# Five rotating one-hot buffers, with the first round's window sums added one half-iteration later on the Vector engine

A Trainium2 kernel in raw Bass, reviewed for correctness before it was run.

## The reference

~~~python
import numpy as np
import jax
import jax.numpy as jnp
def _softmax(x, axis=-1):
    return jax.nn.softmax(x, axis=axis)
def _gelu(x):
    return jax.nn.gelu(x, approximate=True)
def _silu(x):
    return jax.nn.silu(x)
def _sigmoid(x):
    return jax.nn.sigmoid(x)
def _layernorm(x, axis=-1, eps=1e-05):
    m = jnp.mean(x, axis=axis, keepdims=True)
    v = jnp.var(x, axis=axis, keepdims=True)
    return (x - m) / jnp.sqrt(v + eps)
def _scatter_add(tgt, idx, src, axis=0):
    return tgt.at[idx].add(src)
def _segment_sum(src, seg, n):
    return jax.ops.segment_sum(src, seg, n)
kernel_name = 'mk_gnn_resnorm_d2_gnn_r8_c708e9'
def setup_inputs(seed: int=0):
    np.random.seed(seed)
    _w = jnp.asarray
    def _rec_inputs():
        import jax
        import jax.numpy as jnp
        _gk = jax.random.key(seed)
        x = -0.0003713 + 1 * jax.random.normal(jax.random.fold_in(_gk, 1), (12500, 128), jnp.float32)
        src = jax.random.randint(jax.random.fold_in(_gk, 2), (200000,), 0, 12500, jnp.int32)
        dst = jnp.minimum((12500 * jax.random.uniform(jax.random.fold_in(_gk, 3), (200000,)) ** 2.0).astype(jnp.int32), 99999)
        _o = jnp.argsort(dst, stable=True)
        src = src[_o]
        dst = dst[_o]
        edge_attr3_1x32 = jax.random.uniform(jax.random.fold_in(_gk, 12), (200000, 1, 32), jnp.float32, 0.0, 1)
        edge_type_5 = jax.random.randint(jax.random.fold_in(_gk, 14), (200000,), 0, 5, jnp.int32)
        edge_weight1 = jax.random.uniform(jax.random.fold_in(_gk, 15), (200000, 1), jnp.float32, 0.0, 1)
        return (x, src, dst, edge_attr3_1x32, edge_type_5, edge_weight1)
    x, src, dst, edge_attr3_1x32, edge_type_5, edge_weight1 = _rec_inputs()
    def _L0_gnn_setup():
        import jax, jax.numpy as jnp
        import numpy as np
        N, E, D, T = (12500, 200000, 128, 5)
        EPS = 1e-05
        def _bn(x, gamma, beta):
            mu = jnp.mean(x, axis=0)
            var = jnp.mean((x - mu) ** 2, axis=0)
            return gamma * (x - mu) * jax.lax.rsqrt(var + EPS) + beta
        def _round(x, w, b, gamma, beta, src, dst, etype):
            h = jax.nn.relu(_bn(x, gamma, beta))
            h = jnp.einsum('nd,od->no', h, w) + b
            h3 = h.reshape(N, T, D)
            msg = h3[src, etype]
            return jax.ops.segment_sum(msg, dst, num_segments=N)
        key = jax.random.key(seed)
        ks = jax.random.split(key, 8)
        scale = 1.0 / np.sqrt(D)
        return {'features': jax.random.normal(ks[0], (N, D), dtype=jnp.float32), 'src': jax.random.randint(ks[1], (E,), 0, N, dtype=jnp.int32), 'dst': jax.random.randint(ks[2], (E,), 0, N, dtype=jnp.int32), 'etype': jax.random.randint(ks[3], (E,), 0, T, dtype=jnp.int32), 'w1': jax.random.normal(ks[4], (T * D, D), dtype=jnp.float32) * scale, 'b1': jnp.zeros((T * D,), dtype=jnp.float32), 'g1': jnp.ones((D,), dtype=jnp.float32), 'be1': jnp.zeros((D,), dtype=jnp.float32), 'w2': jax.random.normal(ks[5], (T * D, D), dtype=jnp.float32) * scale, 'b2': jnp.zeros((T * D,), dtype=jnp.float32), 'g2': jnp.ones((D,), dtype=jnp.float32), 'be2': jnp.zeros((D,), dtype=jnp.float32)}
    _L0_gnn_all = _L0_gnn_setup()
    _L0_gnn_in = {k: v for k, v in _L0_gnn_all.items() if k in ('w1', 'b1', 'g1', 'be1', 'w2', 'b2', 'g2', 'be2')}
    del _L0_gnn_all
    def _L1_gnn_setup():
        import jax, jax.numpy as jnp
        import numpy as np
        LOG2 = 0.6931471805599453
        def ssp(x):
            return jax.nn.softplus(x) - LOG2
        N_ATOMS = 12500
        N_PAIRS = 200000
        F_ATOM = 128
        F_FILT = 128
        N_RBF = 32
        key = jax.random.key(seed)
        ks = jax.random.split(key, 12)
        s = lambda k, fan_in, shape: jax.random.normal(k, shape, dtype=jnp.float32) / np.sqrt(fan_in)
        return {'x': jax.random.normal(ks[0], (N_ATOMS, F_ATOM), dtype=jnp.float32), 'pairlist': jax.random.randint(ks[1], (2, N_PAIRS), 0, N_ATOMS), 'f_ij': jax.random.uniform(ks[2], (N_PAIRS, 1, N_RBF), dtype=jnp.float32), 'f_ij_cutoff': jax.random.uniform(ks[3], (N_PAIRS, 1), dtype=jnp.float32), 'W_in': s(ks[4], F_ATOM, (F_ATOM, F_FILT)), 'Wf1': s(ks[5], N_RBF, (N_RBF, F_FILT)), 'bf1': jnp.zeros((F_FILT,), dtype=jnp.float32), 'Wf2': s(ks[6], F_FILT, (F_FILT, F_FILT)), 'bf2': jnp.zeros((F_FILT,), dtype=jnp.float32), 'Wo1': s(ks[7], F_FILT, (F_FILT, F_ATOM)), 'bo1': jnp.zeros((F_ATOM,), dtype=jnp.float32), 'Wo2': s(ks[8], F_ATOM, (F_ATOM, F_ATOM)), 'bo2': jnp.zeros((F_ATOM,), dtype=jnp.float32)}
    _L1_gnn_all = _L1_gnn_setup()
    _L1_gnn_in = {k: v for k, v in _L1_gnn_all.items() if k in ('W_in', 'Wf1', 'bf1', 'Wf2', 'bf2', 'Wo1', 'bo1', 'Wo2', 'bo2')}
    del _L1_gnn_all
    return {'x': x, 'src': src, 'dst': dst, 'edge_attr3_1x32': edge_attr3_1x32, 'edge_type_5': edge_type_5, 'edge_weight1': edge_weight1, 'L0_gnn_w1': _L0_gnn_in['w1'], 'L0_gnn_b1': _L0_gnn_in['b1'], 'L0_gnn_g1': _L0_gnn_in['g1'], 'L0_gnn_be1': _L0_gnn_in['be1'], 'L0_gnn_w2': _L0_gnn_in['w2'], 'L0_gnn_b2': _L0_gnn_in['b2'], 'L0_gnn_g2': _L0_gnn_in['g2'], 'L0_gnn_be2': _L0_gnn_in['be2'], 'L1_gnn_W_in': _L1_gnn_in['W_in'], 'L1_gnn_Wf1': _L1_gnn_in['Wf1'], 'L1_gnn_bf1': _L1_gnn_in['bf1'], 'L1_gnn_Wf2': _L1_gnn_in['Wf2'], 'L1_gnn_bf2': _L1_gnn_in['bf2'], 'L1_gnn_Wo1': _L1_gnn_in['Wo1'], 'L1_gnn_bo1': _L1_gnn_in['bo1'], 'L1_gnn_Wo2': _L1_gnn_in['Wo2'], 'L1_gnn_bo2': _L1_gnn_in['bo2']}
def reference(x, src, dst, edge_attr3_1x32, edge_type_5, edge_weight1, L0_gnn_w1, L0_gnn_b1, L0_gnn_g1, L0_gnn_be1, L0_gnn_w2, L0_gnn_b2, L0_gnn_g2, L0_gnn_be2, L1_gnn_W_in, L1_gnn_Wf1, L1_gnn_bf1, L1_gnn_Wf2, L1_gnn_bf2, L1_gnn_Wo1, L1_gnn_bo1, L1_gnn_Wo2, L1_gnn_bo2):
    import jax
    import jax.numpy as jnp
    def _L0_gnn_ref(features, src, dst, etype, w1, b1, g1, be1, w2, b2, g2, be2):
        import jax, jax.numpy as jnp
        import numpy as np
        N, E, D, T = (12500, 200000, 128, 5)
        EPS = 1e-05
        def _bn(x, gamma, beta):
            mu = jnp.mean(x, axis=0)
            var = jnp.mean((x - mu) ** 2, axis=0)
            return gamma * (x - mu) * jax.lax.rsqrt(var + EPS) + beta
        def _round(x, w, b, gamma, beta, src, dst, etype):
            h = jax.nn.relu(_bn(x, gamma, beta))
            h = jnp.einsum('nd,od->no', h, w) + b
            h3 = h.reshape(N, T, D)
            msg = h3[src, etype]
            return jax.ops.segment_sum(msg, dst, num_segments=N)
        h_new = _round(features, w1, b1, g1, be1, src, dst, etype)
        h_new = _round(h_new, w2, b2, g2, be2, src, dst, etype)
        return h_new + features
    def _L1_gnn_ref(x, pairlist, f_ij, f_ij_cutoff, W_in, Wf1, bf1, Wf2, bf2, Wo1, bo1, Wo2, bo2):
        import jax, jax.numpy as jnp
        import numpy as np
        LOG2 = 0.6931471805599453
        def ssp(x):
            return jax.nn.softplus(x) - LOG2
        N_ATOMS = 12500
        N_PAIRS = 200000
        F_ATOM = 128
        F_FILT = 128
        N_RBF = 32
        idx_i, idx_j = (pairlist[0], pairlist[1])
        h = x @ W_in
        W_ij = ssp(f_ij[:, 0, :] @ Wf1 + bf1) @ Wf2 + bf2
        W_ij = W_ij * f_ij_cutoff
        x_ij = h[idx_j] * W_ij
        out = jax.ops.segment_sum(x_ij, idx_i, num_segments=x.shape[0])
        return ssp(out @ Wo1 + bo1) @ Wo2 + bo2
    edge_index = jnp.stack([src, dst])
    x = _layernorm(x + _L0_gnn_ref(x, src, dst, edge_type_5, L0_gnn_w1, L0_gnn_b1, L0_gnn_g1, L0_gnn_be1, L0_gnn_w2, L0_gnn_b2, L0_gnn_g2, L0_gnn_be2), axis=-1)
    x = _layernorm(x + _L1_gnn_ref(x, edge_index, edge_attr3_1x32, edge_weight1, L1_gnn_W_in, L1_gnn_Wf1, L1_gnn_bf1, L1_gnn_Wf2, L1_gnn_bf2, L1_gnn_Wo1, L1_gnn_bo1, L1_gnn_Wo2, L1_gnn_bo2), axis=-1)
    return x
_drawn_inputs = setup_inputs
def setup_inputs(seed=0):
    import zlib
    import numpy as np
    out = dict(_drawn_inputs(seed))
    spreads = {'L0_gnn_b1': (0.0, 0.1),
     'L0_gnn_g1': (1.0, 0.2),
     'L0_gnn_be1': (0.0, 0.1),
     'L0_gnn_b2': (0.0, 0.1),
     'L0_gnn_g2': (1.0, 0.2),
     'L0_gnn_be2': (0.0, 0.1),
     'L1_gnn_bf1': (0.0, 0.1),
     'L1_gnn_bf2': (0.0, 0.1),
     'L1_gnn_bo1': (0.0, 0.1),
     'L1_gnn_bo2': (0.0, 0.1)}
    factors = {}
    for name, (base, spread) in spreads.items():
        noise = np.random.default_rng([zlib.crc32(name.encode()), seed]).standard_normal(out[name].shape)
        drawn = base * np.exp(spread * noise) if base else spread * noise
        out[name] = jnp.asarray(drawn.astype(out[name].dtype))
    for name, factor in factors.items():
        out[name] = (out[name] * factor).astype(out[name].dtype)
    return out
~~~

## The kernel before

This version passed the check below.

Parts that the change does not touch are left out, as marked.

~~~python
import numpy as np
import concourse.bass as bass
from concourse import mybir
from contextlib import ExitStack
N, E, D, T, RBF = 12500, 200000, 128, 5, 32
EPS = 1e-5
P = 128
TD = T * D
WINDOW = 128
GROUP_TILES = 4
GROUP_EDGES = GROUP_TILES * P
HALF_TILES = 2 * GROUP_TILES
ITER_TILES = 2 * HALF_TILES
COLS_HALF = HALF_TILES * P
ITERS = -(-E // (ITER_TILES * P))
HALVES = 2 * ITERS + 2
TILES = ITERS * ITER_TILES
GATHER_SLOTS = 4
PAIRS = ITERS // 2
MSG_SLOTS = 4
MSG_COLS = 20 * 512
COLS = TILES + GATHER_SLOTS * HALF_TILES
LAST_TILES = -(-E // P) - (TILES - HALF_TILES)
GROUPS = TILES // GROUP_TILES
RANGE_PARTS = GROUPS // GROUP_TILES
BLOCKS = -(-N // P)
NPAD = BLOCKS * P
WIDE = 512
WIDE_STEPS = -(-N // WIDE)
CHUNKS = -(-NPAD // WIDE)
NBUF = CHUNKS * WIDE
X_PARTS = 5
X_COLS = N // X_PARTS
BN_CHUNK = 500
SLOTS = 6
OUT_SLOTS = 8
TRANS_ITERS = BLOCKS // SLOTS
LOOP4Y = (CHUNKS - 1) // 4
LOOP8Y = (CHUNKS - 1) // OUT_SLOTS
STORE_LAG = 5
POOL_CHUNKS = CHUNKS - 6
HIGH = BLOCKS
HOT = GROUP_TILES * HIGH
ROW = D + 16
STEP_SLOTS = 8
HOT_SLOTS = 4
PART_ENDS = (36, 68, ITERS)
PARTS = len(PART_ENDS)
PART_STARTS = (0,) + PART_ENDS[:-1]
FIRST_ITERS, LAST_START = PART_ENDS[0], PART_ENDS[PARTS - 2]
GROUPS_IN = [(end - start) * GROUP_TILES for start, end in zip(PART_STARTS, PART_ENDS)]
STEPS_IN = [g + BLOCKS - 1 for g in GROUPS_IN]
BESIDE = ITERS - FIRST_ITERS - 1
TABLE_ITERS = 10
CHUNKS_IN = CHUNKS - 1
CHUNK_ITERS = ITERS - CHUNKS_IN
RAW_ITERS = (5, 5)
RAW_TILES = max(RAW_ITERS) * ITER_TILES
RAW_TWICE = 2 * 16
TURNED = CHUNKS
RAW_BEFORE = (0, RAW_ITERS[0] * ITER_TILES)
FIRST_STEPS = BESIDE * STEP_SLOTS
STEP_STARTS = [(start - FIRST_ITERS) * STEP_SLOTS for start in PART_ENDS[:-1]] + [FIRST_STEPS]
STEPS = FIRST_STEPS + STEPS_IN[-1]
STEPS_KEPT = [end - start for start, end in zip(STEP_STARTS, STEP_STARTS[1:] + [STEPS])]
STEP_LOOPS = (STEPS_IN[-1] - 2) // STEP_SLOTS
STEP_COLS = STEPS + 7
FAR = 1.0e6
EXP_LN_SET = 6
CONSTANTS = 18
assert 0 < LAST_TILES <= GROUP_TILES
assert ITERS % 2 == 0 and all(end % 2 == 0 for end in PART_ENDS) and CHUNK_ITERS % 2 == 0
assert all(2 * n + 2 * n * ITER_TILES - RAW_TWICE + 6 <= 2 * CHUNK_ITERS for n in RAW_ITERS)
assert X_COLS * X_PARTS == N and X_COLS % BN_CHUNK == 0 and GROUPS % 4 == 0
assert all(kept >= n for kept, n in zip(STEPS_KEPT, STEPS_IN)) and FIRST_STEPS <= WIDE and TABLE_ITERS < FIRST_ITERS and HOT <= WIDE and 4 * LOOP4Y == OUT_SLOTS * LOOP8Y == CHUNKS - 1
def gnn_program(nc, dram, out):
    f32, bf16, i32, i16, u8 = mybir.dt.float32, mybir.dt.bfloat16, mybir.dt.int32, mybir.dt.int16, mybir.dt.uint8
    ALU, ACT, AX = mybir.AluOpType, mybir.ActivationFunctionType, mybir.AxisListType
    ds = bass.ds
    ctx = ExitStack()
    with ctx:
        def sb(name, shape, dt=f32):
            return ctx.enter_context(nc.sbuf_tensor(name, shape, dt))
        def pb(name, shape):
            return ctx.enter_context(nc.psum_tensor(name, shape, f32))
        def sem(name):
            return ctx.enter_context(nc.semaphore(name))
        table = [nc.dram_tensor(f"messages_{i}", (NPAD, TD), f32).ap() for i in range(2)]
        node_rows = nc.dram_tensor("node_rows", (NPAD, D), f32).ap()
        htable = nc.dram_tensor("h_in", (NBUF, D), f32).ap()
        x1_rows = nc.dram_tensor("x1_rows", (CHUNKS * P, WIDE), f32).ap()
        sorted_rows = nc.dram_tensor("sorted_rows", (TILES * P, ROW), f32).ap()
        dst_rows = nc.dram_tensor("dst_rows", (RANGE_PARTS + 1, 4 * GROUP_EDGES), i16).ap()
        base_dram = nc.dram_tensor("group_base", (RANGE_PARTS, 4), i32).ap()
        span_dram = nc.dram_tensor("group_span", (RANGE_PARTS, 4), i32).ap()
        buf_x = sb("buf_x", [P, NBUF])
        buf_a = sb("buf_a", [P, NBUF])
        src_idx = sb("src_idx", [P, COLS], i32)
        msg_idx = sb("msg_idx", [P, COLS], i32)
        dst_local = sb("dst_local", [P, COLS])
        cutoff = sb("cutoff", [P, COLS])
        base_row = sb("base_row", [1, GROUPS + 4], i32)
        base_bc = sb("base_bc", [P, GROUPS], i32)
        span_bc = sb("span_bc", [P, GROUPS], i32)
        flag_f = sb("flag_f", [P, 1])
        flag_i = sb("flag_i", [P, 1], i32)
        edge_rows = sb("edge_rows", [P, 2 * HALF_TILES * ROW])
        onehot = sb("onehot", [P, 2, HALF_TILES, WINDOW])
        work = sb("work", [P, 10 * WIDE])
        x_onehot = sb("x_onehot", [P, GROUP_TILES, WIDE])
        x_rem = sb("x_rem", [P, GROUP_TILES])
        h_stage = sb("h_stage", [P, 2, P])
        ones_d = sb("ones_d", [P, P])
        iota_f = sb("iota_f", [P, WIDE])
        part_i = sb("part_i", [P, 1], i32)
        part_f = sb("part_f", [P, 1])
        w_types = [sb(f"w_types_{i}", [P, TD]) for i in range(2)]
        b_types = [sb(f"b_types_{i}", [P, TD]) for i in range(2)]
        gamma = [sb(f"gamma_{i}", [P, 1]) for i in range(2)]
        beta = [sb(f"beta_{i}", [P, 1]) for i in range(2)]
        w_in = sb("w_in", [P, D])
        ident = sb("ident", [P, P])
        wf1 = sb("wf1", [2 * RBF, D])
        bf1 = sb("bf1", [P, 1])
        bf1_below = sb("bf1_below", [P, 1])
        wf2 = sb("wf2", [P, D])
        bias, filter_bias = (sb(name, [1, D]) for name in ("bias", "filter_bias"))
        bias_parts, filter_parts = (sb(name, [1, 3, D], bf16) for name in ("bias_parts", "filter_parts"))
        bias_rows, filter_rows = (sb(name, [3, D], bf16) for name in ("bias_rows", "filter_rows"))
        ones_rows = sb("ones_rows", [3, P], bf16)
# ... lines 131 to 155 left out
        gathered = [[c.rearrange("p (t n) -> p t n", t=HALF_TILES) for c in (
            edge_rows[:, 0:half_cols], edge_rows[:, half_cols:2 * half_cols],
            spare[:, at:at + half_cols], spare[:, at + half_cols:at + 2 * half_cols])]
            for spare, at in ((buf_x, RAW_ITERS[0] * ITER_TILES * P), (buf_a, RAW_ITERS[1] * ITER_TILES * P or 3 * WIDE))]
        raw_rows = [c[:, 0:RAW_TILES * P].rearrange("p (t n) -> p t n", n=P) for c in (buf_x, buf_a)]
        row_stages = [buf_a[:, i * WIDE:(i + 1) * WIDE] for i in range(6, CHUNKS)] + [
            x_onehot[:, 2, :], x_onehot[:, 3, :], work[:, 8 * WIDE:9 * WIDE], work[:, 9 * WIDE:10 * WIDE],
            edge_rows[:, 3 * WIDE + P:4 * WIDE + P], onehot[:, :, :, :].rearrange("p h t n -> p (h t n)")[:, COLS:COLS + 2 * P]]
        y_row_stage = buf_x[:, (CHUNKS - 1) * WIDE:CHUNKS * WIDE]
        masks_apart = GROUPS // T
# ... lines 166 to 169 left out
        raw_picked = work[:, 2320 + TD:2320 + 2 * TD].rearrange("p (t d) -> p t d", t=T)
        raw_hot = work[:, WIDE:WIDE + COLS_HALF].rearrange("p (t n) -> p t n", n=WINDOW)
        msg_halves = [c[:, h * HALF_TILES * ROW:(h + 1) * HALF_TILES * ROW].rearrange("p (t n) -> p t n", t=HALF_TILES)
                      for c in (edge_rows, buf_a[:, MSG_COLS:MSG_COLS + 2 * HALF_TILES * ROW]) for h in range(2)]
# ... lines 174 to 181 left out
        place_stage = work[:, SLOTS * TD + 3 * HOT:SLOTS * TD + 3 * HOT + 2 * HALF_TILES].rearrange("p (h t) -> p h t", h=2)
        x1_stage = buf_a[:, 2 * WIDE:3 * WIDE]
        rows_in = buf_a[:, 2 * WIDE:2 * WIDE + STEP_SLOTS * GROUP_TILES * ROW].rearrange("p (q t n) -> p q t n", q=STEP_SLOTS, t=GROUP_TILES)
        x_in, squares, centred = (work[:, i * WIDE:(i + 1) * WIDE] for i in range(3))
        square_sum, sd, rstd = (buf_a[:, NPAD + 8 * i:NPAD + 4 + 8 * i] for i in range(3))
        h_rows = buf_a[:, 8 * WIDE:9 * WIDE]
        y_rows = [c[:, i * WIDE:(i + 1) * WIDE] for c in (edge_rows, onehot[:, :, :, :].rearrange("p h t n -> p (h t n)"))
                  for i in range(4)]
        dst_bc = buf_a[:, 0:COLS_HALF].bitcast(i16).rearrange("p (h n) -> p h n", h=2)
        h_win = buf_a[:, 7168:7680].rearrange("p (h j n) -> p h j n", h=2, j=2)
        x_dst = buf_a[:, 7680:8192]
        x_h = buf_a[:, 5632:5632 + P]
        places = msg_idx
        f_sb = buf_a[0:2 * RBF, 16 * WIDE:16 * WIDE + 2 * GROUP_EDGES].rearrange("p (h n) -> p h n", h=2)
        spread = onehot[:, :, :, :].rearrange("p h t n -> p h (t n)")
        step_hot = [work[:, i * WIDE:(i + 1) * WIDE].rearrange("p (t n) -> p t n", t=GROUP_TILES) for i in (2, 3, 8, 9)]
        window_at = dst_local[:, 0:STEP_COLS]
        step_group = dst_local[0:1, STEP_COLS:2 * STEP_COLS].bitcast(i32)
        step_column = src_high[0:1, 0:2 * STEP_COLS].bitcast(i32)
        x1_in = buf_a[:, 12 * WIDE:16 * WIDE].rearrange("p (q n) -> p q n", q=4)
        spare_hots = [x_onehot[:, 2 * i:2 * i + 2, :].rearrange("p a (t n) -> p (a t) n", n=WINDOW) for i in range(2)]
        hots = [onehot[:, 0], onehot[:, 1]] + spare_hots
        dst_groups = buf_a[0:RANGE_PARTS, 0:4 * GROUP_EDGES].bitcast(i32).rearrange("p (g n) -> p g n", g=4)
        dst_short = buf_a[0:RANGE_PARTS, 4 * GROUP_EDGES:6 * GROUP_EDGES].bitcast(i16)
        dst_tiles = onehot[:, :, :, :].rearrange("p h t n -> p (h t n)")[:, 0:COLS].bitcast(i32)
        src_split = onehot[:, :, :, :].rearrange("p h t n -> p (h t n)")[:, 0:COLS].bitcast(i32)
        type_tiles = edge_rows[:, 0:COLS].bitcast(i32)
        block_counts = [x_onehot[:, i, 0:HOT] for i in range(2)] + [onehot[:, :, :, :].rearrange("p h t n -> p (h t n)")[:, 0:HOT]]
        block_ends, end_column = x_onehot[:, 2, 0:HOT], x_onehot[:, 3, 0:HIGH]
        step_reached = x_onehot[:, 3, HIGH:HIGH + (STEPS + 2) // 2].bitcast(bf16)
        iota_i = x_onehot[:, 0, :].bitcast(i32)
        range_f = x_onehot[0:RANGE_PARTS, 1, 0:8].rearrange("p (a g) -> p a g", a=2)
        range_i = x_onehot[0:RANGE_PARTS, 1, 8:16].bitcast(i32).rearrange("p (a g) -> p a g", a=2)
        off_f = x_onehot[0:RANGE_PARTS, 1, 16:24].rearrange("p (a g) -> p a g", a=2)
        limits = x_onehot[0:RANGE_PARTS, 1, 24:27]
        banks = pb("banks", [P, 8 * WIDE])
        ps_a = [banks[:, 2 * i * WIDE:2 * (i + 1) * WIDE] for i in range(3)]
        ps_b = [banks[:, (4 + i) * WIDE:(5 + i) * WIDE] for i in range(4)]
        ps_z = [ps_a[0][:, j * WIDE:(j + 1) * WIDE] for j in range(2)]
        ps_w = [ps_a[1][:, j * WIDE:(j + 1) * WIDE] for j in range(2)]
        sum_banks = 2 * (ps_b[3], ps_a[0][:, WIDE:2 * WIDE])
        ps_sums = [[bank[:, j * WINDOW:(j + 1) * WINDOW] for j in range(2)] for bank in sum_banks]
        lanes = ps_a[2][:, 0:2 * HOT].rearrange("p (j n) -> p j n", j=2)
        ps_extra = ps_b[2]
        ps_node_rows = ps_w
        ps_raw, ps_raw_turned = ps_a[1][:, 0:TD], ps_a[0][:, 0:P]
        raw_biased = ps_raw.rearrange("p (t d) -> p t d", t=T)
        ps_raw_sums = [ps_b[2][:, (2 + j) * WINDOW:(3 + j) * WINDOW] for j in range(2)]
        ps_counts = [bank[:, 0:HOT] for bank in ps_b[2:4] + [ps_a[0][:, WIDE:2 * WIDE]]]
        ps_before = [bank[:, 0:HOT] for bank in ps_b[0:2] + [ps_a[0][:, 0:WIDE]]]
# ... lines 232 to 235 left out
        ps_mean, ps_hrows, ps_xrows = ps_w[0], ps_w[1], ps_b[2]
        ps_iota = ps_a[2][:, 2 * HOT:2 * HOT + WINDOW]
        ps_step_iota = ps_b[3][:, WIDE - P:WIDE]
        ps_part = ps_b[3][:, WIDE - P - 1:WIDE - P]
# ... lines 240 to 250 left out
        s_clear = sem("acc_cleared")
        s_gather = [[sem(f"gathered_{h}_{j}") for j in range(2)] for h in range(GATHER_SLOTS)]
        s_onehot = [sem(f"onehot_ready_{i}") for i in range(2)]
        s_agg = [sem(f"agg_ready_{i}") for i in range(2)]
# ... lines 255 to 293 left out
        SUMS = 8
        AHEAD = 3
        def scattered(uses):
            return uses * (16 * HALF_TILES)
        RANGE_LINKS = 14
        def rows_out(rnd, q, stores=None):
            each = len(range(q, BLOCKS, SLOTS))
            return ((each if stores is None else stores) + (1 + rnd * each)) * 16
        def first_turn(p, slot):
            return (2 * RAW_ITERS[p] - slot + GATHER_SLOTS - 1) // GATHER_SLOTS
        def gathers(p, slot, j, turn):
            missing = 0 if slot < GATHER_SLOTS - 1 else GROUP_TILES - LAST_TILES if j == 0 else GROUP_TILES
            done = (turn + (1 - first_turn(p, slot))) * GROUP_TILES - (missing if isinstance(turn, int) and turn == PAIRS - 1 else 0)
            return (done + p * ((PAIRS - first_turn(0, slot)) * GROUP_TILES - missing)) * 16
        def raw_tile(p, k):
            n = k - 2 * RAW_ITERS[p]
            if n >= RAW_TWICE:
                n = RAW_TWICE + (n - RAW_TWICE) // 2 if n % 2 == 0 else -1
            return n if 0 <= n < RAW_ITERS[p] * ITER_TILES else None
        def raw_half(p, k):
            t = raw_tile(p, k)
            return t // HALF_TILES if t is not None and t % HALF_TILES == HALF_TILES - 1 else None
# ... lines 316 to 322 left out
        def _(sp):
# ... lines 324 to 391 left out
            load_x(CHUNKS_IN)
            def load_windows(h, bases):
                for j in range(2):
                    sp.dma_start(h_win[:, h, j, :], htable[ds(bases[j], WINDOW), :]).then_inc(s_win_in[h], 16)
            def load_bases(r):
                return nc.values_load_multi_w_load_instructions(
# ... lines 398 to 493 left out
            for q in range(STEP_SLOTS):
                sp.wait_ge(s_step_in[q], 16 * len(range(q, STEPS, STEP_SLOTS)))
            for q in range(4):
                sp.wait_ge(s_x1_in[q], 16 * len(range(q, CHUNKS, 4)))
            for q in range(OUT_SLOTS):
                sp.wait_ge(s_fin_out[q], 16 * (len(range(q, CHUNKS, OUT_SLOTS)) + 1))
        @block.gpsimd
        def _(pool):
            nc.gpsimd.iota(iota_i, [[1, WIDE]], base=0, channel_multiplier=0).then_inc(s_iota, 1)
            nc.gpsimd.iota(part_i[:, :], [[0, 1]], base=0, channel_multiplier=1).then_inc(s_iota, 1)
            def gather_pass(p, source, last_wait):
                for s, v in last_wait:
                    pool.wait_ge(s, v)
                for half in range(2 * RAW_ITERS[p], 2 * ITERS):
                    h = half % GATHER_SLOTS
                    if half >= 2 * RAW_ITERS[p] + GATHER_SLOTS:
                        pool.wait_ge(s_agg[p], half + (1 - 2 * RAW_ITERS[p] - GATHER_SLOTS))
                    for t in range(LAST_TILES if half == 2 * ITERS - 1 else HALF_TILES):
                        nc.gpsimd.indirect_dma_start(
# ... lines 513 to 587 left out
        def _(act):
# ... lines 589 to 653 left out
            def convolution_step(r):
                for h in range(2):
                    k, slot = r * 2 + h, r % 2 * 2 + h
                    act.wait_ge(s_cut, k + 4)
                    if r >= 2:
                        act.wait_ge(s_scat[slot], scattered(r // 2))
                    for j in range(2):
                        act.wait_ge(s_hexp, k * 2 + (j + 1))
# ... lines 662 to 707 left out
        def _(dve):
            chain_sem, chain_at = None, 0
            def begin_chain(s, at=0):
                nonlocal chain_sem, chain_at
                chain_sem, chain_at = s, at
# ... lines 713 to 795 left out
            def message_rows(rnd):
# ... lines 797 to 804 left out
                for n in range(TRANS_ITERS * SLOTS, BLOCKS):
                    add_bias(n, n % SLOTS, n // SLOTS)
            def build_onehot(p, half, slot):
                shape = [P, HALF_TILES, WINDOW]
                nc.vector.tensor_tensor(
# ... lines 810 to 883 left out
            def step_table():
                begin_chain(s_table)
                dve.wait_ge(s_steps, PARTS)
                for i, (n, first) in enumerate(zip(STEPS_KEPT, STEP_STARTS)):
# ... lines 888 to 896 left out
                    if i < PARTS - 1:
                        link(nc.vector.memset(window_at[:, first + STEPS_IN[i]:first + n], FAR))
            def accumulate(p, acc, r, h, j, bases, slot):
                g = (r - RAW_ITERS[p]) * 4 + (2 * h + j)
                dve.wait_ge(s_agg[p], (r - RAW_ITERS[p]) * 2 + (h + 1))
                dve.wait_ge(s_acc[p], g + SUMS)
                at = acc[:, ds(bases[2 * h + j], WINDOW)]
                nc.vector.tensor_tensor(at, at, ps_sums[slot][j], ALU.add).then_inc(s_acc[p], 1)
            def beyond_window(p, acc, r, h):
                for j in range(2):
                    g = r * 4 + (2 * h + j)
# ... lines 908 to 918 left out
                    with dve.Fori(0, WIDE_STEPS) as b:
# ... lines 920 to 927 left out
                        dve.wait_ge(s_xagg[p], step + 1)
                        at = acc[:, ds(b * WIDE, WIDE)]
                        nc.vector.tensor_tensor(at, at, ps_extra[:, :], ALU.add)
                    nc.vector.drain()
            def load_bases(r):
                return nc.values_load_multi_w_load_instructions(
                    base_row[0:1, ds(r * 4, 4)], engines=[mybir.EngineType.DVE], min_val=0, max_val=N - WINDOW,
                    skip_runtime_bounds_check_because="computed as a minimum with N - WINDOW")[1]
            def y_chunk(m):
                dve.wait_ge(s_xt_in, m * 16 + 16)
# ... lines 938 to 962 left out
            def rank_half(p, it, h, i):
                k = it * 2 + h
                if p == 0:
                    count_lanes(k, h, 0, i)
                    build_high(p, it + h, 1 - h)
                    count_lanes(k, h, 1, i)
                else:
                    pair_lanes(k, h, i)
                    build_high(p, it + h, 1 - h)
# ... lines 972 to 974 left out
            def part_of(it):
                return len([end for end in PART_ENDS if it >= end])
            def ranked_with(p, k):
                raw = 2 * RAW_ITERS[p]
                n = k - raw
                first = n + min(n // HALF_TILES, raw)
                return range(first, first + 1 + (n % HALF_TILES == HALF_TILES - 1 and n // HALF_TILES < raw))
            def bias_raw(p, t):
                n = RAW_BEFORE[p] + t
# ... lines 984 to 1000 left out
            def onehot_raw(p, half):
                n = RAW_BEFORE[p] // HALF_TILES + half
                if n:
                    dve.wait_ge(s_raw_agg, n)
                shape = [P, HALF_TILES, WINDOW]
                nc.vector.tensor_tensor(
                    raw_hot, ps_iota.unsqueeze(1).broadcast_to(shape),
                    dst_local[:, half * HALF_TILES:(half + 1) * HALF_TILES].unsqueeze(2).broadcast_to(shape),
                    ALU.is_equal).then_inc(s_raw_hot, 1)
            def accumulate_raw(p, acc, half, added):
                bases = nc.values_load_multi_w_load_instructions(
                    base_row[0:1, 2 * half:2 * half + 2], engines=[mybir.EngineType.DVE], min_val=0, max_val=N - WINDOW,
                    skip_runtime_bounds_check_because="computed as a minimum with N - WINDOW")[1]
                dve.wait_ge(s_acc[p], added + SUMS)
                n = RAW_BEFORE[p] // HALF_TILES + half
                dve.wait_ge(s_raw_agg, n + 1)
                for j in range(2):
                    if n or j:
                        dve.wait_ge(s_raw_acc, 2 * n + j)
                    at = acc[:, ds(bases[j], WINDOW)]
                    nc.vector.tensor_tensor(at, at, ps_raw_sums[j], ALU.add).then_inc(s_raw_acc, 1)
                dve.wait_ge(s_raw_acc, 2 * n + 2)
            def raw_beyond(p, acc):
                for half in range(2 * RAW_ITERS[p]):
                    for t in range(half * HALF_TILES, (half + 1) * HALF_TILES):
                        bias_raw(p, t)
                        pick_raw(p, t)
                        message_raw(p, t)
                    onehot_raw(p, half)
                    rank_half(p, half // 2, half % 2, 0)
                    accumulate_raw(p, acc, half, 0)
                    beyond_window(p, acc, half // 2, half % 2)
                    if p == 1:
                        keep_places(half // 2, half % 2, half)
            def round_half(p, acc, r, u, h, i, bases, beyond):
                k = r * 2 + h
                t = None if beyond else raw_tile(p, k - 2)
                if beyond:
                    ranked = ()
                    build_onehot(p, k + 1, 1 - h)
                    rank_half(p, r, h, i)
                else:
                    ranked = ranked_with(p, k)
                    if k + AHEAD < 2 * ITERS:
                        build_onehot(p, k + AHEAD, (2 * u + h + AHEAD) % 4)
                    if t is not None:
                        bias_raw(p, t)
                    if raw_half(p, k - 2) is not None:
                        onehot_raw(p, raw_half(p, k - 2))
                    if p == 1 and k == 2 * ITERS - 1:
                        accumulate(p, acc, r, h, 0, bases, 2 * u + h)
                        last_y()
                    for m in ranked:
                        if p == 1 and m // 2 in PART_STARTS[1:] and m % 2 == 0:
                            load_lanes(PART_STARTS.index(m // 2))
                        rank_half(p, m // 2, m % 2, part_of(m // 2))
                        if p == 1 and m != ranked[-1]:
                            keep_places(m // 2, m % 2, m)
                    if t is not None:
                        pick_raw(p, t)
                closing = isinstance(r, int) and r == ITERS - 1 and h == 1
                summed = closing and p == 1 and not beyond
                if beyond:
                    beyond_window(p, acc, r, h)
                for j in range(0 if summed else 1 if closing else 2):
                    accumulate(p, acc, r, h, j, bases, 2 * u + h)
                if beyond:
                    if p == 1:
                        keep_places(r, h, k)
                else:
                    if t is not None:
                        message_raw(p, t)
                    if raw_half(p, k - 4) is not None:
                        accumulate_raw(p, acc, raw_half(p, k - 4), (k + 1 - 2 * RAW_ITERS[p]) * 2)
                    if p == 1:
                        keep_places(ranked[-1] // 2, ranked[-1] % 2, ranked[-1])
            def round_loop(p, acc, first, end, i, beyond):
                whole = end // 2 - (end == ITERS)
                for r in range(first, first + first % 2):
                    bases = load_bases(r)
                    for h in range(2):
                        round_half(p, acc, r, r % 2, h, i, bases, beyond)
                for r2 in turns(dve, (first + 1) // 2, whole, beyond):
                    for u in range(2):
                        r = r2 * 2 + u
                        bases = load_bases(r)
                        for h in range(2):
                            round_half(p, acc, r, u, h, i, bases, beyond)
                for r in range(2 * whole, end):
                    bases = load_bases(r)
                    for h in range(2):
                        round_half(p, acc, r, r % 2, h, i, bases, beyond)
            def hots_ahead(p):
                for half in range(2 * RAW_ITERS[p], 2 * RAW_ITERS[p] + AHEAD):
                    build_onehot(p, half, half % GATHER_SLOTS)
            def count_beyond():
                build_onehot(0, 2 * RAW_ITERS[0], 0)
                raw_beyond(0, buf_a)
                for i in range(PARTS):
                    round_loop(0, buf_a, max(RAW_ITERS[0], PART_STARTS[i]), PART_ENDS[i], i, True)
                dve.wait_ge(s_acc[0], GROUPS - 1 - 4 * RAW_ITERS[0] + SUMS)
                with dve.Fori(0, CHUNKS_IN) as c:
                    node_stats(1, buf_a, c)
            def count_round():
                hots_ahead(0)
                round_loop(0, buf_a, RAW_ITERS[0], CHUNK_ITERS, None, False)
                for r2 in turns(dve, CHUNK_ITERS // 2, PAIRS):
                    for u in range(2):
                        r = r2 * 2 + u
                        bases = load_bases(r)
                        dve.wait_ge(s_acc[0], (r - RAW_ITERS[0]) * 4 + SUMS)
                        node_stats(1, buf_a, r - CHUNK_ITERS)
                        for h in range(2):
                            round_half(0, buf_a, r, u, h, None, bases, False)
            def rank_beyond():
                build_onehot(1, 2 * RAW_ITERS[1], 0)
                raw_beyond(1, buf_x)
                for i in range(PARTS):
# ... lines 1119 to 1129 left out
            def chunk_step(r, u, first):
                m = r - CHUNK_ITERS
                bases = load_bases(r)
                if not first:
                    scale_rows(m - 1)
                dve.wait_ge(s_acc[1], (r - RAW_ITERS[1]) * 4 + SUMS)
                y_chunk(m)
                round_half(1, buf_x, r, u, 0, None, bases, False)
                centre(m)
                round_half(1, buf_x, r, u, 1, None, bases, False)
            def rank_round():
                hots_ahead(1)
                round_loop(1, buf_x, RAW_ITERS[1], CHUNK_ITERS, None, False)
                for u in range(2):
                    chunk_step(CHUNK_ITERS + u, u, u == 0)
                for r2 in turns(dve, CHUNK_ITERS // 2 + 1, PAIRS):
                    for u in range(2):
                        chunk_step(r2 * 2 + u, u, False)
            def round_pass(p):
                dve.wait_ge(s_clear, 2 * p + 2)
                dve.wait_ge(s_row_ready[p], BLOCKS + SLOT3)
                nc.vector.tensor_copy(ps_iota, iota_f[:, 0:WINDOW]).then_inc(s_ps_iota, 1)
                dve.wait_ge(s_ps_iota, p + 1)
                build_high(p, 0, 0)
# ... lines 1154 to 1190 left out
            def spread_beyond(r, h):
                with dve.Fori(0, 2) as j:
# ... lines 1193 to 1198 left out
                    nc.vector.drain()
                    nc.vector.scalar_tensor_tensor(out=x_dst, in0=dst, scalar=float(WINDOW), in1=x_onehot[:, 0, :],
                                                   op0=ALU.is_ge, op1=ALU.mult)
                    nc.vector.drain()
# ... lines 1203 to 1224 left out
            def add_segment(k, q, column, bank):
                dve.wait_ge(s_seg, k + (1 + STEP_SLOTS))
                dve.wait_ge(s_added, k + SLOT2)
                at = buf_x[:, ds(column, P)]
                nc.vector.tensor_tensor(at, at, ps_seg[bank], ALU.add).then_inc(s_added, 1)
            def convolution_step(r, u, uses, beyond, adding=False):
                for h in range(2):
# ... lines 1232 to 1355 left out
            for m in range((LOOP8Y - 1) * OUT_SLOTS, CHUNKS):
                q = m % OUT_SLOTS
                output_step(m, q, 16 * (m // 4 + 1), 16 * (m // OUT_SLOTS) + 16, m + 1 < CHUNKS)
                if m - 2 >= POOL_CHUNKS and m < CHUNKS - 1:
                    normalise(m - 2)
            for m in range(CHUNKS - 3, CHUNKS):
                normalise(m)
        @block.tensor
        def _(pe):
# ... lines 1365 to 1392 left out
            def transform(rnd):
                def transform_block(n, j):
                    pe.wait_ge(s_h_ready[rnd], n + 1)
                    pe.wait_ge(s_row_ready[rnd], n + 1)
                    if rnd == 1 and j in (0, 2):
                        pe.wait_ge(s_first, 2 if j == 0 else 2 * PARTS)
                    nc.tensor.matmul(ps_a[j % 3][:, 0:WIDE], h_stage[:, j % 2, :], w_types[rnd][:, 0:WIDE],
                                     start=True, stop=True)
# ... lines 1401 to 1435 left out
                        rows = rows_of(j)
                        pe.wait_ge(s_xoh[p], (k * 2 + j) * WIDE_STEPS + b + 1)
                        for t in range(GROUP_TILES):
                            last = nc.tensor.matmul(ps_extra[:, :], rows[:, t, :], x_onehot[:, t, :],
                                                    start=(t == 0), stop=(t == GROUP_TILES - 1))
                        last.then_inc(s_xagg[p], 1)
            def raw_beyond(p):
                pe.wait_ge(s_row_ready[p], BLOCKS + SLOT3)
                for half in range(2 * RAW_ITERS[p]):
                    for t in range(half * HALF_TILES, (half + 1) * HALF_TILES):
                        turn_raw(p, t)
                        transform_raw(p, t)
                    sum_raw(p, half)
                    sum_beyond(p, lambda j: raw_rows[p][:, half * HALF_TILES + j * GROUP_TILES:half * HALF_TILES + (j + 1) * GROUP_TILES, :],
                               half)
            def aggregate(p, r2, u, h, beyond, between=None):
                r = r2 * 2 + u
                raw = None if beyond else raw_tile(p, r * 2 + h)
                closing = isinstance(r2, int) and r2 == PAIRS - 1 and 2 * u + h == GATHER_SLOTS - 1
                slot = 2 * u + h
                rows_in_slot = gathered[p][slot]
                hot = hots[h if beyond else slot]
                def rows_in(j):
                    if j and closing:
                        return rows_in_slot[:, GROUP_TILES:HALF_TILES, :]
                    pe.wait_ge(s_gather[slot][j], gathers(p, slot, j, r2))
                    return rows_in_slot[:, j * GROUP_TILES:(j + 1) * GROUP_TILES, :]
                if beyond:
                    sum_beyond(p, rows_in, r * 2 + h)
                for j in range(2):
                    if j and between:
                        between()
                    if j and closing:
                        continue
                    rows_in_group = rows_in(j)
                    if j == 0:
                        pe.wait_ge(s_onehot[p], r2 * 4 + (2 * u + h + 1 - 2 * RAW_ITERS[p]))
                        pe.wait_ge(s_acc[p], r2 * 8 + (4 * u + 2 * h - 4 * RAW_ITERS[p] + 6))
                    tiles = LAST_TILES if closing else GROUP_TILES
                    for t in range(tiles):
                        last = nc.tensor.matmul(ps_sums[slot][j], rows_in_group[:, t, :], hot[:, j * GROUP_TILES + t, :],
                                                start=(t == 0), stop=(t == tiles - 1))
                last.then_inc(s_agg[p], 1)
                if not beyond:
                    if raw_tile(p, r * 2 + h - 1) is not None:
                        transform_raw(p, raw_tile(p, r * 2 + h - 1))
                    if raw is not None:
                        turn_raw(p, raw)
                    if raw_half(p, r * 2 + h - 3) is not None:
                        sum_raw(p, raw_half(p, r * 2 + h - 3))
            def mean(m):
                pe.wait_ge(s_y, m + 1)
# ... lines 1488 to 1512 left out
            def count_round(beyond):
                if beyond:
                    raw_beyond(0)
                if beyond:
                    round_loop(0, RAW_ITERS[0], ITERS, True)
                else:
                    round_loop(0, RAW_ITERS[0], CHUNK_ITERS, False)
                    for r in range(CHUNK_ITERS, ITERS):
                        aggregate(0, r // 2, r % 2, 0, False)
                        pe.wait_ge(s_acc[0], (r - RAW_ITERS[0]) * 4 + SUMS)
                        turn_nodes(TURNED + r - CHUNK_ITERS, r - CHUNK_ITERS, buf_a)
                        aggregate(0, r // 2, r % 2, 1, False)
                pe.wait_ge(s_count, 4 * ITERS + 1)
                pe.wait_ge(s_acc[0], GROUPS - 1 - 4 * RAW_ITERS[0] + SUMS)
                if beyond:
                    pe.wait_ge(s_bn[1], CHUNKS_IN)
                for m in range(0 if beyond else CHUNKS - 1, CHUNKS):
                    turn_nodes(TURNED + m, m, buf_a)
                for i in range(PARTS):
# ... lines 1532 to 1540 left out
            def rank_round():
                round_loop(1, RAW_ITERS[1], CHUNK_ITERS, False)
                for r2 in turns(pe, CHUNK_ITERS // 2, PAIRS):
                    for u in range(2):
                        aggregate(1, r2, u, 0, False, lambda: mean(r2 * 2 + (u - CHUNK_ITERS)))
                        aggregate(1, r2, u, 1, False, lambda: rows(r2 * 2 + (u - CHUNK_ITERS)))
            for rnd in range(2):
                transform(rnd)
# ... lines 1549 to 1552 left out
                with pe.If(flag > 0):
                    if rnd == 0:
                        count_round(True)
                    else:
                        rank_beyond()
                with pe.Else():
                    if rnd == 0:
                        count_round(False)
                    else:
                        rank_round()
            mean(CHUNKS_IN)
# ... lines 1564 to 1677 left out
def kernel(**inputs):
# ... lines 1679 to 1706 left out
    dram = {n: nc.dram_tensor(f"in_{n}", a.shape, mybir.dt.from_np(a.dtype), kind="ExternalInput").ap()
            for n, a in arrays.items()}
    out = nc.dram_tensor("out", (NBUF, D), mybir.dt.float32, kind="ExternalOutput").ap()
# ... lines 1710 to 1713 left out
~~~

## The change

In the first message-passing round the Vector engine adds each half's PSUM window sums one half later, so it need not stall on the Tensor engine's newest matmuls. A fifth one-hot buffer keeps the look-ahead of three halves safe although the Vector engine has now seen one aggregation fewer. Both engines pick the buffer from the absolute half number modulo `len(hots)`. From the half just before the chunk phase, and throughout the second round, sums are again added in their own half.

~~~diff
--- before.py
+++ after.py
@@ -105,8 +105,9 @@
         flag_f = sb("flag_f", [P, 1])
         flag_i = sb("flag_i", [P, 1], i32)
         edge_rows = sb("edge_rows", [P, 2 * HALF_TILES * ROW])
         onehot = sb("onehot", [P, 2, HALF_TILES, WINDOW])
+        fifth_hot = sb("fifth_hot", [P, HALF_TILES, WINDOW])
         work = sb("work", [P, 10 * WIDE])
         x_onehot = sb("x_onehot", [P, GROUP_TILES, WIDE])
         x_rem = sb("x_rem", [P, GROUP_TILES])
         h_stage = sb("h_stage", [P, 2, P])
@@ -199,9 +200,9 @@
         step_group = dst_local[0:1, STEP_COLS:2 * STEP_COLS].bitcast(i32)
         step_column = src_high[0:1, 0:2 * STEP_COLS].bitcast(i32)
         x1_in = buf_a[:, 12 * WIDE:16 * WIDE].rearrange("p (q n) -> p q n", q=4)
         spare_hots = [x_onehot[:, 2 * i:2 * i + 2, :].rearrange("p a (t n) -> p (a t) n", n=WINDOW) for i in range(2)]
-        hots = [onehot[:, 0], onehot[:, 1]] + spare_hots
+        hots = [onehot[:, 0], onehot[:, 1]] + spare_hots + [fifth_hot[:, :, :]]
         dst_groups = buf_a[0:RANGE_PARTS, 0:4 * GROUP_EDGES].bitcast(i32).rearrange("p (g n) -> p g n", g=4)
         dst_short = buf_a[0:RANGE_PARTS, 4 * GROUP_EDGES:6 * GROUP_EDGES].bitcast(i16)
         dst_tiles = onehot[:, :, :, :].rearrange("p h t n -> p (h t n)")[:, 0:COLS].bitcast(i32)
         src_split = onehot[:, :, :, :].rearrange("p h t n -> p (h t n)")[:, 0:COLS].bitcast(i32)
@@ -1031,8 +1032,9 @@
                     accumulate_raw(p, acc, half, 0)
                     beyond_window(p, acc, half // 2, half % 2)
                     if p == 1:
                         keep_places(half // 2, half % 2, half)
+            unsummed = {}
             def round_half(p, acc, r, u, h, i, bases, beyond):
                 k = r * 2 + h
                 t = None if beyond else raw_tile(p, k - 2)
                 if beyond:
@@ -1041,9 +1043,9 @@
                     rank_half(p, r, h, i)
                 else:
                     ranked = ranked_with(p, k)
                     if k + AHEAD < 2 * ITERS:
-                        build_onehot(p, k + AHEAD, (2 * u + h + AHEAD) % 4)
+                        build_onehot(p, k + AHEAD, (k + AHEAD) % len(hots))
                     if t is not None:
                         bias_raw(p, t)
                     if raw_half(p, k - 2) is not None:
                         onehot_raw(p, raw_half(p, k - 2))
@@ -1061,18 +1063,23 @@
                 closing = isinstance(r, int) and r == ITERS - 1 and h == 1
                 summed = closing and p == 1 and not beyond
                 if beyond:
                     beyond_window(p, acc, r, h)
-                for j in range(0 if summed else 1 if closing else 2):
-                    accumulate(p, acc, r, h, j, bases, 2 * u + h)
+                late = p == 0 and not beyond and k < 2 * CHUNK_ITERS - 1
+                for at in (unsummed.pop(p, None), None if late else (r, h, bases, 2 * u + h)):
+                    if at is not None:
+                        for j in range(0 if summed else 1 if closing else 2):
+                            accumulate(p, acc, at[0], at[1], j, at[2], at[3])
+                if late:
+                    unsummed[p] = (r, h, bases, 2 * u + h)
                 if beyond:
                     if p == 1:
                         keep_places(r, h, k)
                 else:
                     if t is not None:
                         message_raw(p, t)
                     if raw_half(p, k - 4) is not None:
-                        accumulate_raw(p, acc, raw_half(p, k - 4), (k + 1 - 2 * RAW_ITERS[p]) * 2)
+                        accumulate_raw(p, acc, raw_half(p, k - 4), (k + (not late) - 2 * RAW_ITERS[p]) * 2)
                     if p == 1:
                         keep_places(ranked[-1] // 2, ranked[-1] % 2, ranked[-1])
             def round_loop(p, acc, first, end, i, beyond):
                 whole = end // 2 - (end == ITERS)
@@ -1091,9 +1098,9 @@
                     for h in range(2):
                         round_half(p, acc, r, r % 2, h, i, bases, beyond)
             def hots_ahead(p):
                 for half in range(2 * RAW_ITERS[p], 2 * RAW_ITERS[p] + AHEAD):
-                    build_onehot(p, half, half % GATHER_SLOTS)
+                    build_onehot(p, half, half % len(hots))
             def count_beyond():
                 build_onehot(0, 2 * RAW_ITERS[0], 0)
                 raw_beyond(0, buf_a)
                 for i in range(PARTS):
@@ -1453,9 +1460,9 @@
                 raw = None if beyond else raw_tile(p, r * 2 + h)
                 closing = isinstance(r2, int) and r2 == PAIRS - 1 and 2 * u + h == GATHER_SLOTS - 1
                 slot = 2 * u + h
                 rows_in_slot = gathered[p][slot]
-                hot = hots[h if beyond else slot]
+                hot = hots[h if beyond else (r * 2 + h) % len(hots)]
                 def rows_in(j):
                     if j and closing:
                         return rows_in_slot[:, GROUP_TILES:HALF_TILES, :]
                     pe.wait_ge(s_gather[slot][j], gathers(p, slot, j, r2))
~~~

## The check

The check is the build for the chip, then a run in the instruction-level simulator with its race detector on. The run must end, and the outputs must be finite and agree with the reference within bounds. The ways it can end:

A. it passes
B. a data race: two accesses to the same memory (SBUF, PSUM or DRAM) that nothing orders, a PSUM bank conflict among them
C. a semaphore race: a wait that different increments can meet, or an increment or clear that is not ordered with a wait and can change what the wait sees
D. deadlock or hang: instructions wait on each other for ever, whether the build finds the cycle, the simulator stops, or the run times out
E. NaN or inf turns up in an output or on the way
F. wrong values: finite, but they differ from the reference by more than the check allows
G. a read of memory that was never written or still holds another tile's data, or an access out of bounds
H. the build refuses the kernel: no space, an operand or instruction that the hardware rules do not allow, or a check of the builder such as low-precision accumulation
I. the chip stops the program with an error

## The review, before the run

Notation: k = 2r+h, m = k − 2·RAW_ITERS = k − 10. ITERS = 98 and CHUNK_ITERS = 74. The changed path is unrolled with integer r, because `raw_tile` and `k + AHEAD < 2 * ITERS` already need integers.

**One-hot reuse.** `build_onehot` shows no wait before its write, so reuse rests on earlier Vector waits.
- Step k writes buffer (k+3)%5, last read by half k−2. That needs `s_agg` ≥ m−1.
- Late step k−1 accumulated half k−2, waiting on `(r - RAW_ITERS[p]) * 2 + (h + 1)` = m−1. This is exact.
- First reuse: k=12 writes buffer 0, used by half 10. Step 11 accumulated half 10.
- With four buffers this delay would have raced; the fifth pays for it. Round two is not late, so it has slack.
- PE reads `(r * 2 + h) % len(hots)` and waits for `s_onehot` ≥ m+1. Builds are issued in half order, so index and count agree. The beyond path keeps `hots[h]` on both engines.

**Aliases of the buffers.**
- `hots_ahead` now fills 0,1,2 and the first step fills 3; before it was 2,3,0 and then 1. No semaphore wait lies between `hots_ahead` and that first build. The same four regions are therefore written under the same ordering, including the `row_stages` tail in `onehot[:,1]`.
- Half 195 now uses `onehot[:,0]`, which `block_counts[2]` and `spread` reuse. PE issues later matmuls after it, and the Vector engine waits for its `s_agg` in the closing accumulate.

**PSUM sums.** `sum_banks` has only two distinct banks, so halves m and m+2 share columns.
- PE waits for `s_acc` ≥ 2m+6. With the base of 8 that the first accumulate requires, this means halves through m−2 are added.
- While the Vector engine reads half m−1, PE may write half m in the other bank. Half m+1 waits for 2m+8. This closes the bank collision the Trainium skill's "PSUM — Partial Sum Buffer" page warns of.

**Deadlock.** Late step m needs aggregate m−1, which needs accumulation m−3, done in step m−2.
- `bias_raw` at step k needs PE's transform at step k−1, which needs accumulation of half k−3, also done.
- `sum_raw` at PE step k needs the message from Vector step k−1. `accumulate_raw` at step k needs PE step k−1. No cycle.
- A given `s_acc` value now implies the same or a later Vector position, so implicit PE orderings only strengthen.

**Counts.** After late step m, 2m sums are issued. `accumulate_raw` waits on `(k + (not late) - 2 * RAW_ITERS[p]) * 2` = 2m, plus `SUMS`. At k=147 `late` is false: halves 146 and 147 are both added.
- `round_loop(0, ..., 74)` covers r=5..73, so k=147 is its last half and `unsummed` is empty afterwards. PE and `node_stats` waits at r=74 see every earlier half.
- The last raw tile, 79, falls at k=136 and its `accumulate_raw` at k=140, inside the late span.
- `closing` occurs only at r=97, when nothing is pending, so its shorter j range cannot drop a late sum.

**Addresses.** The saved tuple keeps r, h, bases and slot. Half (r,1) is added after `load_bases(r+1)`, so two old base registers must survive that load. Existing code already keeps two bases live across the two loaded in `accumulate_raw`. Hundreds of unrolled loads imply allocation by lifetime rather than fixed registers.

**Space, least trusted.** `fifth_hot` adds 4096 bytes per partition. The visible tensors before it total about 198,000 bytes; `src_high`, if it is a separate two-byte tensor of COLS, adds 3200. With `fifth_hot` that is near 205,400. The skill's "SBUF — State Buffer" page leaves about 208 KiB (212,992) after DMA scratch. Roughly 7,600 bytes remain for the hidden declarations, which should mostly be small weights and statistics. It likely fits, but the hidden lines leave this open.

**Numerics and initialisation.** Each one-hot is fully written before PE reads it. Only the interleaving of raw and ordinary fp32 adds changes.

Chances: A 81%, B 4%, C 1%, D 2%, E 0.5%, F 3%, G 1%, H 7%, I 0.5%.

Forecast: A

## The result

The version passed the check. It also gave the right result on a Trainium2 chip.

## An earlier try

An earlier version of this change failed with a data race:

~~~text
RaceCondition: Single-core race (core 0)
WRITE(x_onehot) without proper synchronization with prior op READ(x_onehot) which is PE instruction #296, but this WRITE is only synchronized with PE instructions through #295.
Prior Instruction I-72425 :  PE Matmult wait:S[acc_done_0]>=6 out=[dt.float32@banks_set+3584:[[4096, 128], [1, 128]]] in=[dt.float32@x_onehot_set:[[2048, 128], [1, 128]], dt.float32@buf_x_set+10240:[[12800, 128], [1, 128]]] start_tensor_calc=True stop_tensor_calc=False tile_size=(128, 128) tile_position=(0, 0) 
Current Instruction I-37245 : DVE TensorTensor out=[dt.float32@x_onehot_set:[[2048, 128], [1, 1024]]] in=[dt.float32@banks_set+2832:[[4096, 128], [0, 8], [1, 128]], dt.float32@dst_local_set+112:[[1600, 128], [1, 8], [0, 128]]] op=AluOpType.is_equal  update:S[onehot_ready_0]++1
~~~

From that version to this one:

~~~diff
--- before.py
+++ after.py
@@ -100,18 +100,19 @@
         dst_local = sb("dst_local", [P, COLS])
         cutoff = sb("cutoff", [P, COLS])
         base_row = sb("base_row", [1, GROUPS + 4], i32)
         base_bc = sb("base_bc", [P, GROUPS], i32)
         span_bc = sb("span_bc", [P, GROUPS], i32)
         flag_f = sb("flag_f", [P, 1])
         flag_i = sb("flag_i", [P, 1], i32)
         edge_rows = sb("edge_rows", [P, 2 * HALF_TILES * ROW])
         onehot = sb("onehot", [P, 2, HALF_TILES, WINDOW])
+        fifth_hot = sb("fifth_hot", [P, HALF_TILES, WINDOW])
         work = sb("work", [P, 10 * WIDE])
         x_onehot = sb("x_onehot", [P, GROUP_TILES, WIDE])
         x_rem = sb("x_rem", [P, GROUP_TILES])
         h_stage = sb("h_stage", [P, 2, P])
         ones_d = sb("ones_d", [P, P])
         iota_f = sb("iota_f", [P, WIDE])
         part_i = sb("part_i", [P, 1], i32)
         part_f = sb("part_f", [P, 1])
         w_types = [sb(f"w_types_{i}", [P, TD]) for i in range(2)]
@@ -194,19 +195,19 @@
         places = msg_idx
         f_sb = buf_a[0:2 * RBF, 16 * WIDE:16 * WIDE + 2 * GROUP_EDGES].rearrange("p (h n) -> p h n", h=2)
         spread = onehot[:, :, :, :].rearrange("p h t n -> p h (t n)")
         step_hot = [work[:, i * WIDE:(i + 1) * WIDE].rearrange("p (t n) -> p t n", t=GROUP_TILES) for i in (2, 3, 8, 9)]
         window_at = dst_local[:, 0:STEP_COLS]
         step_group = dst_local[0:1, STEP_COLS:2 * STEP_COLS].bitcast(i32)
         step_column = src_high[0:1, 0:2 * STEP_COLS].bitcast(i32)
         x1_in = buf_a[:, 12 * WIDE:16 * WIDE].rearrange("p (q n) -> p q n", q=4)
         spare_hots = [x_onehot[:, 2 * i:2 * i + 2, :].rearrange("p a (t n) -> p (a t) n", n=WINDOW) for i in range(2)]
-        hots = [onehot[:, 0], onehot[:, 1]] + spare_hots
+        hots = [onehot[:, 0], onehot[:, 1]] + spare_hots + [fifth_hot[:, :, :]]
         dst_groups = buf_a[0:RANGE_PARTS, 0:4 * GROUP_EDGES].bitcast(i32).rearrange("p (g n) -> p g n", g=4)
         dst_short = buf_a[0:RANGE_PARTS, 4 * GROUP_EDGES:6 * GROUP_EDGES].bitcast(i16)
         dst_tiles = onehot[:, :, :, :].rearrange("p h t n -> p (h t n)")[:, 0:COLS].bitcast(i32)
         src_split = onehot[:, :, :, :].rearrange("p h t n -> p (h t n)")[:, 0:COLS].bitcast(i32)
         type_tiles = edge_rows[:, 0:COLS].bitcast(i32)
         block_counts = [x_onehot[:, i, 0:HOT] for i in range(2)] + [onehot[:, :, :, :].rearrange("p h t n -> p (h t n)")[:, 0:HOT]]
         block_ends, end_column = x_onehot[:, 2, 0:HOT], x_onehot[:, 3, 0:HIGH]
         step_reached = x_onehot[:, 3, HIGH:HIGH + (STEPS + 2) // 2].bitcast(bf16)
         iota_i = x_onehot[:, 0, :].bitcast(i32)
@@ -1037,19 +1038,19 @@
                 k = r * 2 + h
                 t = None if beyond else raw_tile(p, k - 2)
                 if beyond:
                     ranked = ()
                     build_onehot(p, k + 1, 1 - h)
                     rank_half(p, r, h, i)
                 else:
                     ranked = ranked_with(p, k)
                     if k + AHEAD < 2 * ITERS:
-                        build_onehot(p, k + AHEAD, (2 * u + h + AHEAD) % 4)
+                        build_onehot(p, k + AHEAD, (k + AHEAD) % len(hots))
                     if t is not None:
                         bias_raw(p, t)
                     if raw_half(p, k - 2) is not None:
                         onehot_raw(p, raw_half(p, k - 2))
                     if p == 1 and k == 2 * ITERS - 1:
                         accumulate(p, acc, r, h, 0, bases, 2 * u + h)
                         last_y()
                     for m in ranked:
                         if p == 1 and m // 2 in PART_STARTS[1:] and m % 2 == 0:
@@ -1057,19 +1058,19 @@
                         rank_half(p, m // 2, m % 2, part_of(m // 2))
                         if p == 1 and m != ranked[-1]:
                             keep_places(m // 2, m % 2, m)
                     if t is not None:
                         pick_raw(p, t)
                 closing = isinstance(r, int) and r == ITERS - 1 and h == 1
                 summed = closing and p == 1 and not beyond
                 if beyond:
                     beyond_window(p, acc, r, h)
-                late = not beyond and k < 2 * CHUNK_ITERS - 1
+                late = p == 0 and not beyond and k < 2 * CHUNK_ITERS - 1
                 for at in (unsummed.pop(p, None), None if late else (r, h, bases, 2 * u + h)):
                     if at is not None:
                         for j in range(0 if summed else 1 if closing else 2):
                             accumulate(p, acc, at[0], at[1], j, at[2], at[3])
                 if late:
                     unsummed[p] = (r, h, bases, 2 * u + h)
                 if beyond:
                     if p == 1:
                         keep_places(r, h, k)
@@ -1092,19 +1093,19 @@
                         bases = load_bases(r)
                         for h in range(2):
                             round_half(p, acc, r, u, h, i, bases, beyond)
                 for r in range(2 * whole, end):
                     bases = load_bases(r)
                     for h in range(2):
                         round_half(p, acc, r, r % 2, h, i, bases, beyond)
             def hots_ahead(p):
                 for half in range(2 * RAW_ITERS[p], 2 * RAW_ITERS[p] + AHEAD):
-                    build_onehot(p, half, half % GATHER_SLOTS)
+                    build_onehot(p, half, half % len(hots))
             def count_beyond():
                 build_onehot(0, 2 * RAW_ITERS[0], 0)
                 raw_beyond(0, buf_a)
                 for i in range(PARTS):
                     round_loop(0, buf_a, max(RAW_ITERS[0], PART_STARTS[i]), PART_ENDS[i], i, True)
                 dve.wait_ge(s_acc[0], GROUPS - 1 - 4 * RAW_ITERS[0] + SUMS)
                 with dve.Fori(0, CHUNKS_IN) as c:
                     node_stats(1, buf_a, c)
             def count_round():
@@ -1454,19 +1455,19 @@
                     sum_raw(p, half)
                     sum_beyond(p, lambda j: raw_rows[p][:, half * HALF_TILES + j * GROUP_TILES:half * HALF_TILES + (j + 1) * GROUP_TILES, :],
                                half)
             def aggregate(p, r2, u, h, beyond, between=None):
                 r = r2 * 2 + u
                 raw = None if beyond else raw_tile(p, r * 2 + h)
                 closing = isinstance(r2, int) and r2 == PAIRS - 1 and 2 * u + h == GATHER_SLOTS - 1
                 slot = 2 * u + h
                 rows_in_slot = gathered[p][slot]
-                hot = hots[h if beyond else slot]
+                hot = hots[h if beyond else (r * 2 + h) % len(hots)]
                 def rows_in(j):
                     if j and closing:
                         return rows_in_slot[:, GROUP_TILES:HALF_TILES, :]
                     pe.wait_ge(s_gather[slot][j], gathers(p, slot, j, r2))
                     return rows_in_slot[:, j * GROUP_TILES:(j + 1) * GROUP_TILES, :]
                 if beyond:
                     sum_beyond(p, rows_in, r * 2 + h)
                 for j in range(2):
                     if j and between:
~~~

## Which parts matter

Each of these was run through the same check:

- the change without its part at lines 1074 to 1074 (from `accumulate_raw(p, acc, raw_half(p, k - 4), (k + 1 - 2 * RAW_ITERS[p]) `) of the kernel before: deadlocked ("DeadlockException: Deadlock detected! / simulate(): machine quiescent with 13 timeline(s) still parked — deadlock: /   core 0 I-12095: parked on SemWait { wait: SyncWait { sync_type: semaphore, id: 141, ant_name: Some("agg_ready_0"), wait_mode: sem_ge_imm, wait_value: Some(14), wait_reg: None }, receive_overhead_ns: 8 }")

## Why

Throughout, k = 2r + h and m = k − 10, because `RAW_ITERS` is (5, 5).

**One-hot reuse.** Step k of the Vector engine writes buffer (k+3) mod 5, last read by half k−2. Step k−1, being late, has accumulated half k−2 behind `dve.wait_ge(s_agg[p], (r - RAW_ITERS[p]) * 2 + (h + 1))`. That wait covers every matmul of that half, because `last.then_inc(s_agg[p], 1)` sits on the last one. There is no spare step while round one's sums are late. Step 11 writes buffer 4, which no earlier half of the fast path has used. Step 12 writes buffer 0 for half 15, after step 11 waited for half 10.

The earlier try decides this. It delayed the sums but kept four buffers. The racing write reads `dst_local_set+112`, and 112 / 8 is half 14, so it is the build at k = 11. Its slot was (2 + 1 + 3) % 4 = 2, the start of `x_onehot`. The prior read waits for `acc_done_0` >= 6, which is 2m + 6 with m = 0: the first matmul of half 10, slot 2. At k = 10 the delayed code accumulated nothing, and at k = 11 the build precedes the accumulate. Nothing had made the Vector engine wait for half 10.

**Both engines pick the same buffer.** The build uses `(k + AHEAD) % len(hots)` and the Tensor engine uses `(r * 2 + h) % len(hots)`. Leaving `% 4` or `slot` on one side would pair a half with another half's one-hot. This is not run.

**The raw accumulate's count.** A late step m has issued 2m sums, so `(k + (not late) - 2 * RAW_ITERS[p]) * 2` waits for exactly those, plus `SUMS`. They must be finished, since both kinds of add read and write `acc`.

The run without this part deadlocked. Raw tile 7 falls at k = 17, so the first `accumulate_raw` is at k = 21. The old expression waits there for 24 + 8 = 32. Eleven halves (10 to 20) have been added, which gives 30. The increments to 32 come from the pop in step 22, later in the same Vector stream, so the waiter stands in front of its own holder.

The rest follows. The Tensor engine needs 2m + 6 <= 30, so it stops at half 22 and `s_agg[0]` stops at 13. The GpSimd gather of half 27 waits for 27 − 13 = 14, which fits the printed `agg_ready_0` wait. The Vector engine's own parked line is not printed.

**PSUM sums.** `sum_banks` repeats two banks. Half m+1 shares its bank with half m−1 and waits for `s_acc` >= 2m + 8, which means half m−1 has been added. A delay of one half fits. A longer delay is not run.

**Leaving the delay.** At k = 147 `late` is false, so halves 146 and 147 are both added. `s_acc` can then reach 276 + 8, which the wait before `node_stats` asks for at r = 74. With the bound at `2 * CHUNK_ITERS`, half 147 would be popped only after that wait, and the Vector engine would block itself. This is not run.

**Not settled.** The earlier try also delayed round two, and it stopped in round one, so no run tells whether `p == 0` is needed. Both failing runs show the fast path of round one; nothing shown exercises the path beyond the window. No timing is shown, so any gain in speed is open.

## On a chip

The result states that this version also gave the right result on a Trainium2 chip. Two engines in one PSUM bank and the same 32 partitions at once are, by the Trainium skill's "PSUM — Partial Sum Buffer", an error and not a stall; here the `s_agg` wait orders the Vector engine's read after the window sums, and the `s_acc` wait orders the rewrite of a sum bank after that read. Nothing shown reports the speed on the chip.

## The review in hindsight

The forecast was right. The deciding step was "Late step k−1 accumulated half k−2, waiting on" m−1, "This is exact", followed by "With four buffers this delay would have raced; the fifth pays for it." The earlier try confirms that sentence: the build of half 14 raced with the matmul reading half 10.

The count "After late step m, 2m sums are issued" was also borne out, since the run with the old expression deadlocked. The review showed that the new count matches, but did not work out what the old one would do: the first `accumulate_raw` at k = 21 would ask for 32 where 30 can arrive.

Space was named as the least trusted place, with a chance of 7% for a refused build. That rested on declarations left out above, and the build settled it. The one-hot reuse, the tightest ordering in the change, was closed from printed lines.

## What to carry to other kernels

When a consumer's wait moves one step later, look for every buffer whose reuse silently relied on that wait. Here four rotating buffers had no step to spare, and the delay of one step needed a fifth. Recount every absolute semaphore target in the same instruction stream as well: a target one step too high makes an engine wait for increments that stand later in its own program. Check the step at which the delay ends too, by counting what is still pending there against the next fixed wait.
